# A change to a kernel

A Trainium2 kernel in raw Bass. Each change is traced through the code before it is run; then its result is given, and at the end why.

## The inputs

From the reference program:

~~~python
kernel_name = 'mk_xattn_ffn_d1_seqx_r2_9a7529'
~~~

The reference program's inputs, by name, type and shape:

~~~text
x: float32 [4, 1024, 512]
ctx_1024: float32 [4, 1024, 512]
L0_ffn_weight: float32 [512, 512]
~~~

## The kernel

This version passes the check below. Parts that the changes do not touch are left out, as marked.

~~~python
from contextlib import ExitStack
import concourse.bass as bass
from concourse import mybir
ALU = mybir.AluOpType
ACT = mybir.ActivationFunctionType
AX_X = mybir.AxisListType.X
F32 = mybir.dt.float32
F32R = mybir.dt.float32r
BF16 = mybir.dt.bfloat16
P = 128
B, L, D = 4, 1024, 512
NT = L // P
NC = D // P
HD = D // 2
HALF = L // 2
HT = NT // 2
EPS = 1e-5
QPOS, QNEG = 7.0, -8.0
# ... lines 19 to 41 stand in the diff
def item_of_tile(j, i):
    return next(k for k, (key, first, end) in enumerate(ITEMS) if key == j and first <= P * i < end)
def has_diagonal(k):
    return ITEMS[k][1] == P * ITEMS[k][0]
def diagonals_before(b, k):
    return NT * b + sum(has_diagonal(i) for i in range(k))
def build(nc, x_in, ctx_in, w_in, ident_in, had_in, mask_in, out):
    with ExitStack() as stack:
        def sb(name, shape, dt=F32):
            return stack.enter_context(nc.sbuf_tensor(name, shape, dt))
        def sem(name):
            return stack.enter_context(nc.semaphore(name))
        def bank(name):
            return stack.enter_context(nc.psum_tensor(name, [P, D], F32))
        ps_item = [bank(f"ps_item{i}") for i in range(2)]
        ps_att = [bank(f"ps_att{i}") for i in range(2)]
        ps_ut = bank("ps_ut")
        ps_had = bank("ps_had")
        ps_qt = stack.enter_context(nc.psum_tensor("ps_qt", [P, 2 * D], BF16))
        ps_ffn = bank("ps_ffn")
        ident = sb("ident", [P, P])
        ident_b = sb("ident_b", [P, P], BF16)
# ... lines 64 to 70 stand in the diff
        round_up = sb("round_up", [P, 1])
        eps = sb("eps", [P, 1])
        ones = sb("ones", [P, P])
        w_raw = sb("w_raw", [P, NC, D])
        w_abs = sb("w_abs", [P, NC])
        w_scale = sb("w_scale", [P, NC])
        w_thr = sb("w_thr", [P, NC])
        w_nthr = sb("w_nthr", [P, NC])
        w_below = sb("w_below", [P, NC, D], BF16)
        w_tern = sb("w_tern", [P, NC, D], BF16)
        w_diag = sb("w_diag", [P, NC, P])
        w_t = sb("w_t", [P, NC, D], BF16)
        w_row = sb("w_row", [P, D])
# ... lines 84 to 86 left out
        x_raw = sb("x_raw", [P, NT, D])
        x_hi = sb("x_hi", [P, NT, D], F32R)
        x_lo = sb("x_lo", [P, NT, D], F32R)
        a_hi = sb("a_hi", [P, item_base(NI)], F32R)
        a_lo = sb("a_lo", [P, item_base(NI)], F32R)
        z = sb("z", [P, 4, D])
        u = sb("u", [P, 2, D])
        ut_hi = sb("ut_hi", [P, D], F32R)
        ut_lo = sb("ut_lo", [P, D], F32R)
        junk = sb("junk", [P, D])
        v = sb("v", [P, D])
        qt = sb("qt", [P, NC, P], BF16)
# ... lines 99 to 109 stand in the diff
        h_top = sb("h_top", [P, NT, 2])
# ... lines 111 to 117 stand in the diff
        stored = [sem(f"stored{i}") for i in range(4)]
        item_done = sem("item_done")
        att_done = sem("att_done")
# ... lines 121 to 124 left out
        wt_done = sem("wt_done")
        w_row_sum = sem("w_row_sum")
        kt_hi_done = sem("kt_hi_done")
        w_abs_done = sem("w_abs_done")
        w_diag_done = sem("w_diag_done")
        w_row_done = sem("w_row_done")
# ... lines 131 to 150 stand in the diff
        inv_done = sem("inv_done")
        qt_copied = sem("qt_copied")
        q_scale_done = sem("q_scale_done")
        y_scaled = sem("y_scaled")
        last_y_done = sem("last_y_done")
        w_scale_done = sem("w_scale_done")
        w_thr_done = sem("w_thr_done")
# ... lines 158 to 169 stand in the diff
        kt_chunks = ctx_in.rearrange("b (c p) t -> p (b c) t", p=P)
        w_rows = w_in.rearrange("(k p) i -> p k i", p=P)
# ... lines 172 to 175 left out
        def unit(n):
            half, c = divmod(n, NC)
            return c, slice(HALF * half, HALF * half + HALF)
        def item_parts(k):
            _, first, end = ITEMS[k]
            cols = slice(item_base(k), item_base(k + 1))
            return ps_item[k % 2][:, 0:end - first], a_hi[:, cols], a_lo[:, cols]
# ... lines 183 to 189 stand in the diff
            def load_kt(b, n):
                c, rows = unit(n)
# ... lines 192 to 197 stand in the diff
                for s in range(SLOTS):
                    if not last and s < 2:
                        sp.wait_ge(kt_lo_done[s], NC * b + NC)
# ... lines 201 to 207 stand in the diff
                        store_y(b, s - 3)
                if last:
                    sp.wait_ge(last_y_done, 1)
# ... lines 211 to 232 stand in the diff
            for i in range(4):
                sp.wait_ge(stored[i], 16 * B * NT // 4)
        @block.tensor
        def _(pe):
            def item(b, k):
                j, first, end = ITEMS[k]
                ps = ps_item[k % 2]
                at_start = isinstance(b, int) and b == 0
# ... lines 241 to 244 left out
                if not (at_start and k < 2):
                    pe.wait_ge(item_lo, NI * b + k - 1)
                n = end - first
                steps = [(c, l, r) for l, r in ((kt_hi, kt_hi), (kt_hi, kt_lo), (kt_lo, kt_hi)) for c in range(NC)]
                for n_step, (c, l, r) in enumerate(steps):
                    if at_start and k == 0 and n_step < NC:
                        pe.wait_ge(kt_hi_done, c + 1)
                    elif at_start and k == 0 and n_step < 2 * NC:
                        pe.wait_ge(kt_lo_done[0], c + 1)
# ... lines 254 to 275 stand in the diff
            def hadamard(b, i):
                pe.wait_ge(ut_lo_done, NT * b + i + 1)
                for half in range(2):
                    out_cols = slice(2 * P * half, 2 * P * half + 2 * P)
                    for c in range(2):
                        cols = slice(P * (2 * half + c), P * (2 * half + c) + P)
                        nc.tensor.matmul(had_bank(b, i)[:, out_cols], ut_hi[:, cols], had_r[:, c, :], start=(c == 0), stop=False)
                        last = nc.tensor.matmul(had_bank(b, i)[:, out_cols], ut_lo[:, cols], had_r[:, c, :], start=False,
                                                stop=(c == 1))
                last.then_inc(had_done, 1)
            def transpose_q(b, i):
                pe.wait_ge(v_done, NT * b + i + 1)
                for c in range(NC):
                    last = nc.tensor.transpose(ps_qt[:, P * c:P * c + P], v_low[:, P * c:P * c + P], ident_b[:])
                last.then_inc(qt_done, 1)
            def ffn(b, i):
                pe.wait_ge(qt_copied, NT * b + i + 1)
                pe.wait_ge(y_scaled, NT * b + i)
# ... lines 294 to 344 stand in the diff
        def _(act):
            def split_kt(b, n):
                c, rows = unit(n)
                if not (isinstance(b, int) and b == 0):
                    act.wait_ge(item_done, NI * (b - 1) + (NI if n >= NC else NI - HT))
                act.wait_ge(kt_in[n], 16 * b + 16)
                nc.scalar.copy(kt_hi[:, c, rows], kt_raw[:, c, rows]).then_inc(kt_hi_done, 1)
# ... lines 352 to 371 stand in the diff
            def quantise(b, i):
# ... lines 373 to 429 stand in the diff
        @block.vector
        def _(dve):
            def split_kt(b, n):
                c, rows = unit(n)
                dve.wait_ge(kt_hi_done, NU * b + n + 1)
# ... lines 435 to 453 stand in the diff
            def mean_variance(b, i):
                dve.wait_ge(bn_done, NT * b + i + 1)
                nc.vector.bn_aggr(mv[:, i, :], bn[:, i, :]).then_inc(mv_done, 1)
            def centre_lo(b, i):
                dve.wait_ge(x_hi_done, NT * b + i + 1)
# ... lines 459 to 473 stand in the diff
            def row_scale(b, i):
                at = slice(i, i + 1)
                dve.wait_ge(had_done, NT * b + i + 1)
                nc.vector.tensor_reduce(h_max[:, at], had_bank(b, i)[:], AX_X, ALU.max,
# ... lines 478 to 480 left out
                nc.vector.tensor_scalar(h_top[:, i, 1:2], h_max[:, at], h_top[:, i, 0:1], 1.0 / QPOS, ALU.max,
                                        ALU.mult).then_inc(top_done, 1)
                dve.wait_ge(top_done, NT * b + i + 1)
                nc.vector.reciprocal(h_inv[:, i, :], h_top[:, i, :]).then_inc(inv_done, 1)
            def copy_qt(b, i):
                dve.wait_ge(inv_done, NT * b + i + 1)
                nc.vector.tensor_scalar(q_scale[:, i:i + 1], h_top[:, i, 1:2], h_inv[:, i, 0:1], QMIN, ALU.mult,
                                        ALU.mult).then_inc(q_scale_done, 1)
                dve.wait_ge(qt_done, NT * b + i + 1)
                nc.vector.tensor_scalar(qt[:], ps_qt[:, 0:D].rearrange("p (c t) -> p c t", c=NC), BIAS, QPOS,
                                        ALU.subtract, ALU.min).then_inc(qt_copied, 1)
            def scale_ffn(b, i):
                dve.wait_ge(ffn_done, NT * b + i + 1)
                dve.wait_ge(q_scale_done, NT * b + i + 1)
# ... lines 495 to 565 stand in the diff
                nc.vector.tensor_scalar(w_scale[:, at], w_abs[:, at], 1.0 / D, QMIN, ALU.mult, ALU.max).then_inc(w_scale_done, 1)
                dve.wait_ge(w_scale_done, k + 1)
                nc.vector.tensor_scalar(w_nthr[:, at], w_scale[:, at], -0.5, None, ALU.mult).then_inc(w_thr_done, 1)
                nc.vector.tensor_scalar(w_thr[:, at], w_scale[:, at], 0.5, None, ALU.mult).then_inc(w_thr_done, 1)
                dve.wait_ge(w_thr_done, 2 * k + 2)
                nc.vector.tensor_scalar(w_below[:, k, :], w_raw[:, k, :], w_nthr[:, at], None, ALU.is_lt).then_inc(w_below_done, 1)
            def ternary(k):
# ... lines 573 to 614 stand in the diff
        def _(pool):
# ... lines 616 to 643 stand in the diff
                nc.gpsimd.tensor_scalar(floor_sq[:, at], z_sq[:, at], QMIN * QMIN, D * EPS * QMIN * QMIN, ALU.mult,
                                        ALU.add).then_inc(floor_sq_done, 1)
                pool.wait_ge(floor_sq_done, NT * b + i + 1)
# ... lines 647 to 652 stand in the diff
                    if 1 <= s <= NT:
                        scale_floor(b, s - 1)
# ... lines 655 to 691 stand in the diff
def kernel(x, ctx_1024, L0_ffn_weight):
# ... lines 693 to 696 left out
    had = np.ones((1, 1), np.float32)
    while had.shape[0] < P:
        had = np.block([[had, had], [had, -had]])
# ... lines 700 to 713 left out
~~~

## The check

Each version is built for the chip and then run in the instruction-level simulator with its race detector on. The run must end, and the outputs must be finite and agree with the reference within bounds. A version can fail by a data race, a semaphore race, a deadlock, NaN or inf, wrong values, a read of memory that it has not written, or a refusal by the build. The simulator fills memory that was never written with NaN and refuses most reads of bytes that still belong to an earlier tile.

## Change 1, to the kernel above

~~~diff
--- before.py
+++ after.py
@@ -19,23 +19,16 @@
 QMIN = 1e-5
 BIAS = 192.0
 ROUND = 1.5 * 2.0**23 + 0x4340
-CONSTS = 2 * 16
-POOL_CONSTS = 5
+POOL_CONSTS = 7
 ITEMS = ([(j, P * j, HALF) for j in range(HT - 1)] + [(HT - 1, HALF - P, HALF + P)]
          + [(j, HALF, L) for j in range(HT - 1)] + [(HT - 1, HALF + P, L)] + [(j, P * j, L) for j in range(HT, NT)])
 NI = len(ITEMS)
 SLOTS = NT + 2
-FRONT_A = [[(0, 5), (0, 6)], [(0, 7)], [(0, 9)], [(0, 10)], [(0, 11)], [], [], [],
-           [(1, 0)], [(1, 2), (1, 3)]]
-FRONT_B = [[], [(0, 8)], [], [], [], [], [], [],
-           [(1, 1)], [(1, 4)]]
 EARLY = 5
-UNITS = [[], [], [0], [1], [2, 3], [4], [5, 6], [7], [], []]
-POOL_UNITS = (0, 1, 2, 4, 5, 7)
-FIRST_POOL_UNITS = (4, 5)
+UNITS = [[], [], [0], [1], [2], [3, 4], [5, 6], [7], [], []]
+FIRST_POOL_UNITS = (4, 6, 7)
 NU = 2 * NC
 AHEAD = 2
-CUTS = (5, 3)
 STATS_AHEAD = 5
 def item_base(k):
     return sum(end - first for _, first, end in ITEMS[:k])
@@ -64,7 +57,7 @@
         had = sb("had", [P, P])
         had_r = sb("had_r", [P, 2, 2 * P], F32R)
         mask = sb("mask", [P, P])
-        mean_scales = sb("mean_scales", [P, 2])
+        minus_one = sb("minus_one", [P, 1])
         minus_half = sb("minus_half", [P, 1])
         half_power = sb("half_power", [P, 1])
         one = sb("one", [P, 1])
@@ -99,11 +92,11 @@
         y = sb("y", [P, 4, D])
         bn = sb("bn", [P, NT, 6])
         mv = sb("mv", [P, NT, 2])
-        mean_pm = sb("mean_pm", [P, NT, 2])
+        neg_mean = sb("neg_mean", [P, NT])
         var_eps = sb("var_eps", [P, NT])
         rstd = sb("rstd", [P, NT])
-        x_gain = sb("x_gain", [P, NT])
-        x_shift = sb("x_shift", [P, NT])
+        std = sb("std", [P, NT])
+        gain = sb("gain", [P, NT])
         z_sq = sb("z_sq", [P, NT])
         floor_sq = sb("floor_sq", [P, NT])
         h_max = sb("h_max", [P, NT])
@@ -111,7 +104,8 @@
         h_inv = sb("h_inv", [P, NT, 2])
         q_scale = sb("q_scale", [P, NT])
         mask_in_sem = sem("mask_in_sem")
-        const_in = sem("const_in")
+        ident_in_sem = sem("ident_in_sem")
+        had_in_sem = sem("had_in_sem")
         weight_in = [sem(f"weight_in{k}") for k in range(NC)]
         kt_in = [sem(f"kt_in{n}") for n in range(NU)]
         x_in_sem = [sem(f"x_in{j}") for j in range(NT)]
@@ -131,20 +125,20 @@
         wt_copied = sem("wt_copied")
         item_hi = sem("item_hi")
         x_hi_done = sem("x_hi_done")
+        z_done = sem("z_done")
         sq_done = sem("sq_done")
         ut_hi_done = sem("ut_hi_done")
         v_done = sem("v_done")
         had_r_done = sem("had_r_done")
-        vector_const = sem("vector_const")
         ident_b_done = sem("ident_b_done")
         kt_lo_done = [sem(f"kt_lo_done{half}") for half in range(2)]
         masked = sem("masked")
+        diag_done = sem("diag_done")
         item_lo = sem("item_lo")
         bn_done = sem("bn_done")
         mv_done = sem("mv_done")
         x_lo_done = sem("x_lo_done")
-        z_done = sem("z_done")
-        lower_done = sem("lower_done")
+        u_done = sem("u_done")
         ut_lo_done = sem("ut_lo_done")
         max_done = sem("max_done")
         top_done = sem("top_done")
@@ -158,12 +152,11 @@
         w_below_done = sem("w_below_done")
         w_tern_done = sem("w_tern_done")
         pool_const = sem("pool_const")
-        mean_pm_done = sem("mean_pm_done")
+        neg_mean_done = sem("neg_mean_done")
         var_eps_done = sem("var_eps_done")
         rstd_done = sem("rstd_done")
-        x_affine_done = sem("x_affine_done")
-        x_sum_done = sem("x_sum_done")
-        upper_done = sem("upper_done")
+        std_done = sem("std_done")
+        gain_done = sem("gain_done")
         floor_sq_done = sem("floor_sq_done")
         floor_done = sem("floor_done")
         y_done = sem("y_done")
@@ -183,7 +176,7 @@
         def had_bank(b, i):
             return ps_item[0] if isinstance(b, int) and (b, i) == (B - 1, NT - 1) else ps_had
         v_low = v[:].bitcast(BF16)[:, 0:2 * D:2]
-        wt_banks = [ps_qt[:], ps_had[:].bitcast(BF16)]
+        wt_banks = [ps_qt[:], ps_ffn[:].bitcast(BF16)]
         block = stack.enter_context(nc.Block())
         @block.sync
         def _(sp):
@@ -192,6 +185,8 @@
                 sp.dma_start(kt_raw[:, c:c + 1, rows], kt_chunks[:, bass.ds(NC * b + c, 1), rows]).then_inc(kt_in[n], 16)
             def load_x(b, j):
                 sp.dma_start(x_raw[:, j:j + 1, :], x_rows[:, bass.ds(NT * b + j, 1), :]).then_inc(x_in_sem[j], 16)
+            def load_w(k):
+                sp.dma_start(w_raw[:, k:k + 1, :], w_rows[:, k:k + 1, :]).then_inc(weight_in[k], 16)
             def store_y(b, i):
                 sp.dma_start(out_rows[:, bass.ds(NT * b + i, 1), :], y[:, i % 4:i % 4 + 1, :]).then_inc(stored[i % 4], 16)
             def batch(b, last):
@@ -201,7 +196,7 @@
                         for n in range(NC * s, NC * s + NC):
                             load_kt(b + 1, n)
                     if not last and s < NT:
-                        sp.wait_ge(z_done, NT * b + s + 1)
+                        sp.wait_ge(x_lo_done, NT * b + s + 1)
                         load_x(b + 1, s)
                     if s >= 3:
                         sp.wait_ge(y_done, NT * b + s - 2)
@@ -211,22 +206,21 @@
                 else:
                     sp.wait_ge(y_done, NT * b + NT)
                 store_y(b, NT - 1)
-            def load_w(k):
-                sp.dma_start(w_raw[:, k:k + 1, :], w_rows[:, k:k + 1, :]).then_inc(weight_in[k], 16)
             for n in range(NC):
                 load_kt(0, n)
             load_x(0, 0)
             sp.dma_start(mask[:], mask_in).then_inc(mask_in_sem, 16)
+            sp.dma_start(ident[:], ident_in).then_inc(ident_in_sem, 16)
             load_x(0, 1)
             for n in range(NC, NU):
                 load_kt(0, n)
             for j in range(2, 4):
                 load_x(0, j)
-            sp.dma_start(ident[:], ident_in).then_inc(const_in, 16)
-            sp.dma_start(had[:], had_in).then_inc(const_in, 16)
+            sp.dma_start(had[:], had_in).then_inc(had_in_sem, 16)
+            load_x(0, 4)
             for k in range(NC):
                 load_w(k)
-            for j in range(4, NT):
+            for j in range(5, NT):
                 load_x(0, j)
             for b in range(B):
                 batch(b, b == B - 1)
@@ -254,22 +248,23 @@
                     last = nc.tensor.matmul(ps[:, 0:n], l[:, c, P * j:P * j + P], r[:, c, first:end],
                                             start=(n_step == 0), stop=(n_step == len(steps) - 1))
                 last.then_inc(item_done, 1)
-            def attention(b, i, steps):
-                if steps[0] == 0:
+            def attention(b, i, first, end):
+                if first == 0:
                     pe.wait_ge(item_lo, NI * b + max(item_of_tile(j, i) for j in range(i + 1)) + 1)
                     pe.wait_ge(x_lo_done, NT * b + i + 1)
-                for n in range(*steps):
+                    if not (isinstance(b, int) and b == 0 and i < 2):
+                        pe.wait_ge(sq_done, NT * b + i - 1)
+                for n in range(first, end):
                     j = n // 3
                     k = item_of_tile(j, i)
                     at = item_base(k) + P * i - ITEMS[k][1]
                     l, r = ((a_hi, x_hi), (a_hi, x_lo), (a_lo, x_hi))[n % 3]
                     last = nc.tensor.matmul(ps_att[i % 2][:], l[:, at:at + P], r[:, j, :],
                                             start=(n == 0), stop=(n == 3 * i + 2))
-                if n == 3 * i + 2:
+                if end == 3 * i + 3:
                     last.then_inc(att_done, 1)
             def transpose_u(b, i):
-                pe.wait_ge(upper_done, NT * b + i + 1)
-                pe.wait_ge(lower_done, NT * b + i + 1)
+                pe.wait_ge(u_done, 2 * (NT * b + i + 1))
                 for c in range(NC):
                     last = nc.tensor.transpose(ps_ut[:, P * c:P * c + P], u[:, i % 2, P * c:P * c + P], ident[:])
                 last.then_inc(ut_done, 1)
@@ -294,51 +289,84 @@
                 for c in range(NC):
                     last = nc.tensor.matmul(ps_ffn[:], qt[:, c, :], w_t[:, c, :], start=(c == 0), stop=(c == NC - 1))
                 last.then_inc(ffn_done, 1)
-            def front(b, items, last):
-                for off, k in items:
-                    if not (last and off):
-                        item(b + off, k)
+            def weight_row():
+                pe.wait_ge(w_diag_done, NC)
+                pe.wait_ge(pool_const, POOL_CONSTS)
+                for k in range(NC):
+                    last = nc.tensor.matmul(ps_ffn[:, P * k:P * k + P], ones[:], w_diag[:, k, :], start=True, stop=True)
+                last.then_inc(w_row_sum, 1)
+            def weight_transposes():
+                pe.wait_ge(ident_b_done, 1)
+                pe.wait_ge(w_tern_done, NC)
+                for c in range(NC):
+                    if c == 2:
+                        pe.wait_ge(w_row_done, 1)
+                    for k in range(NC):
+                        last = nc.tensor.transpose(wt_banks[c // 2][:, D * (c % 2) + P * k:D * (c % 2) + P * k + P],
+                                                   w_tern[:, k, P * c:P * c + P], ident_b[:])
+                    if c % 2:
+                        last.then_inc(wt_done, 1)
             def batch(b, last):
-                for s in range(SLOTS):
-                    total = 3 * (s + 1)
-                    cuts = (total - sum(CUTS), total - CUTS[1], total) if 2 <= s < NT else (total, total, total)
-                    if s == 0:
-                        attention(b, s, (0, total))
-                    front(b, FRONT_A[s], last)
-                    if 0 < s < NT:
-                        attention(b, s, (0, cuts[0]))
-                    if 1 <= s <= NT:
-                        transpose_u(b, s - 1)
-                    if s == NT and last:
-                        hadamard(b, s - 1)
-                    if 2 <= s < NT:
-                        attention(b, s, (cuts[0], cuts[1]))
-                    if s >= 2:
-                        transpose_q(b, s - 2)
-                    if 2 <= s < NT:
-                        attention(b, s, (cuts[1], cuts[2]))
-                    front(b, FRONT_B[s], last)
-                    if 1 <= s < NT or (s == NT and not last):
-                        hadamard(b, s - 1)
-                    if s >= 2:
-                        ffn(b, s - 2)
+                first = isinstance(b, int) and b == 0
+                attention(b, 0, 0, 3)
+                item(b, 5)
+                item(b, 6)
+                item(b, 7)
+                attention(b, 1, 0, 6)
+                if first:
+                    pe.wait_ge(ident_in_sem, 16)
+                transpose_u(b, 0)
+                item(b, 8)
+                if first:
+                    weight_row()
+                    pe.wait_ge(had_r_done, 4)
+                hadamard(b, 0)
+                transpose_u(b, 1)
+                item(b, 9)
+                attention(b, 2, 0, 3)
+                if first:
+                    weight_transposes()
+                    pe.wait_ge(wt_copied, 2)
+                transpose_q(b, 0)
+                attention(b, 2, 3, 9)
+                hadamard(b, 1)
+                ffn(b, 0)
+                for i in range(3, 5):
+                    transpose_u(b, i - 1)
+                    item(b, i + 7)
+                    attention(b, i, 0, i + 1)
+                    transpose_q(b, i - 2)
+                    attention(b, i, i + 1, 3 * i + 3)
+                    hadamard(b, i - 1)
+                    ffn(b, i - 2)
+                for i in range(5, NT):
+                    attention(b, i, 0, 2)
+                    transpose_u(b, i - 1)
+                    attention(b, i, 2, 2 + i)
+                    transpose_q(b, i - 2)
+                    attention(b, i, 2 + i, 3 * i + 3)
+                    hadamard(b, i - 1)
+                    ffn(b, i - 2)
+                transpose_u(b, NT - 1)
+                if not last:
+                    item(b + 1, 0)
+                    transpose_q(b, NT - 2)
+                    hadamard(b, NT - 1)
+                    item(b + 1, 1)
+                    ffn(b, NT - 2)
+                    item(b + 1, 2)
+                    transpose_q(b, NT - 1)
+                    item(b + 1, 3)
+                    ffn(b, NT - 1)
+                    item(b + 1, 4)
+                else:
+                    transpose_q(b, NT - 2)
+                    hadamard(b, NT - 1)
+                    ffn(b, NT - 2)
+                    transpose_q(b, NT - 1)
+                    ffn(b, NT - 1)
             for k in range(EARLY):
                 item(0, k)
-            pe.wait_ge(const_in, CONSTS)
-            pe.wait_ge(ident_b_done, 1)
-            pe.wait_ge(w_tern_done, NC)
-            for c in range(NC):
-                for k in range(NC):
-                    last = nc.tensor.transpose(wt_banks[c // 2][:, D * (c % 2) + P * k:D * (c % 2) + P * k + P],
-                                               w_tern[:, k, P * c:P * c + P], ident_b[:])
-                if c % 2:
-                    last.then_inc(wt_done, 1)
-            pe.wait_ge(w_diag_done, NC)
-            pe.wait_ge(vector_const, 3)
-            for k in range(NC):
-                last = nc.tensor.matmul(ps_ffn[:, P * k:P * k + P], ones[:], w_diag[:, k, :], start=True, stop=True)
-            last.then_inc(w_row_sum, 1)
-            pe.wait_ge(had_r_done, 4)
             for b in range(B):
                 batch(b, b == B - 1)
         @block.scalar
@@ -352,20 +380,21 @@
             def item(b, k):
                 ps, hi, _ = item_parts(k)
                 j = ITEMS[k][0]
-                act.wait_ge(rstd_done, NT * b + j + 1)
                 if has_diagonal(k):
-                    act.wait_ge(masked, diagonals_before(b, k) + 1)
+                    act.wait_ge(diag_done, diagonals_before(b, k) + 1)
                 else:
                     act.wait_ge(item_done, NI * b + k + 1)
                 nc.scalar.activation(hi, ps, ACT.Copy, scale=rstd[:, j:j + 1]).then_inc(item_hi, 1)
             def centre_hi(b, i):
-                act.wait_ge(mean_pm_done, NT * b + i + 1)
+                act.wait_ge(neg_mean_done, NT * b + i + 1)
                 nc.scalar.activation(x_hi[:, i, :], x_raw[:, i, :], ACT.Identity,
-                                     bias=mean_pm[:, i, 0:1]).then_inc(x_hi_done, 1)
-            def square(b, i):
-                act.wait_ge(z_done, NT * b + i + 1)
-                nc.scalar.activation(junk[:], z[:, i % 4, :], ACT.Square, bias=mean_pm[:, i, 0:1],
-                                     accum_out=z_sq[:, i:i + 1]).then_inc(sq_done, 1)
+                                     bias=neg_mean[:, i:i + 1]).then_inc(x_hi_done, 1)
+            def keep_z(b, i):
+                act.wait_ge(att_done, NT * b + i + 1)
+                if not (isinstance(b, int) and b == 0 and i < 4):
+                    act.wait_ge(y_done, NT * b + i - 3)
+                nc.scalar.activation(z[:, i % 4, :], ps_att[i % 2][:], ACT.Identity, bias=mv[:, i, 0:1]).then_inc(z_done, 1)
+                nc.scalar.activation(junk[:], ps_att[i % 2][:], ACT.Square, accum_out=z_sq[:, i:i + 1]).then_inc(sq_done, 1)
             def split_u(b, i):
                 act.wait_ge(ut_done, NT * b + i + 1)
                 nc.scalar.copy(ut_hi[:], ps_ut[:]).then_inc(ut_hi_done, 1)
@@ -373,57 +402,85 @@
                 act.wait_ge(inv_done, NT * b + i + 1)
                 nc.scalar.activation(v[:], had_bank(b, i)[:], ACT.Identity, bias=round_up[:],
                                      scale=h_inv[:, i, 1:2]).then_inc(v_done, 1)
-            def front(b, items, last):
-                for off, k in items:
-                    if not (last and off):
-                        item(b + off, k)
-            def batch(b, last):
-                for s in range(SLOTS):
-                    if 1 <= s <= NT:
-                        square(b, s - 1)
-                    if s == NT and last:
-                        split_u(b, s - 1)
-                    if s >= 2:
-                        quantise(b, s - 2)
-                    if s + AHEAD < NT:
-                        centre_hi(b, s + AHEAD)
-                    if s >= NT and not last:
-                        centre_hi(b + 1, s - NT)
-                    front(b, FRONT_A[s], last)
-                    if 1 <= s < NT or (s == NT and not last):
-                        split_u(b, s - 1)
-                    if not last:
-                        for n in UNITS[s]:
-                            split_kt(b + 1, n)
-                    front(b, FRONT_B[s], last)
-            for n in range(NU):
-                split_kt(0, n)
             def weight_sum(k):
                 act.wait_ge(weight_in[k], 16)
                 nc.scalar.activation(w_below[:, k, :], w_raw[:, k, :], ACT.Abs, accum_out=w_abs[:, k:k + 1]).then_inc(w_abs_done, 1)
+            def weight_diagonals():
+                act.wait_ge(w_scale_done, NC)
+                for k in range(NC):
+                    nc.scalar.mul(w_diag[:, k, :], ident[:], w_scale[:, k:k + 1]).then_inc(w_diag_done, 1)
+            def copy_w_row():
+                act.wait_ge(w_row_sum, 1)
+                nc.scalar.copy(w_row[:], ps_ffn[:]).then_inc(w_row_done, 1)
+            def copy_wt(half):
+                act.wait_ge(wt_done, half + 1)
+                nc.scalar.copy(w_t[:, 2 * half:2 * half + 2, :].rearrange("p c o -> p (c o)"), wt_banks[half]).then_inc(wt_copied, 1)
+            def batch(b, last):
+                first = isinstance(b, int) and b == 0
+                keep_z(b, 0)
+                centre_hi(b, 2)
+                item(b, 5)
+                item(b, 6)
+                if first:
+                    weight_diagonals()
+                centre_hi(b, 3)
+                item(b, 7)
+                keep_z(b, 1)
+                split_u(b, 0)
+                if first:
+                    copy_w_row()
+                item(b, 8)
+                centre_hi(b, 4)
+                split_u(b, 1)
+                quantise(b, 0)
+                item(b, 9)
+                if first:
+                    copy_wt(0)
+                    copy_wt(1)
+                if not last:
+                    split_kt(b + 1, 0)
+                keep_z(b, 2)
+                for i in range(3, NT):
+                    quantise(b, i - 2)
+                    split_u(b, i - 1)
+                    if i + AHEAD < NT:
+                        centre_hi(b, i + AHEAD)
+                    if i < 5:
+                        item(b, i + 7)
+                    if not last:
+                        for n in UNITS[i]:
+                            split_kt(b + 1, n)
+                    keep_z(b, i)
+                quantise(b, NT - 2)
+                split_u(b, NT - 1)
+                if not last:
+                    centre_hi(b + 1, 0)
+                    item(b + 1, 0)
+                    quantise(b, NT - 1)
+                    centre_hi(b + 1, 1)
+                    for k in range(1, EARLY):
+                        item(b + 1, k)
+                else:
+                    quantise(b, NT - 1)
+            for n in range(NU):
+                split_kt(0, n)
+            act.wait_ge(ident_in_sem, 16)
+            nc.scalar.copy(ident_b[:], ident[:]).then_inc(ident_b_done, 1)
             item(0, 0)
             centre_hi(0, 0)
             item(0, 1)
             item(0, 2)
+            centre_hi(0, 1)
+            item(0, 3)
             weight_sum(0)
             weight_sum(1)
-            item(0, 3)
-            centre_hi(0, 1)
+            item(0, 4)
             weight_sum(2)
             weight_sum(3)
-            item(0, 4)
-            act.wait_ge(const_in, CONSTS)
+            act.wait_ge(had_in_sem, 16)
             for at, sign in ((had_r[:, 0, 0:P], 1.0), (had_r[:, 0, P:2 * P], 1.0), (had_r[:, 1, 0:P], 1.0),
                              (had_r[:, 1, P:2 * P], -1.0)):
                 nc.scalar.activation(at, had[:], ACT.Copy, scale=sign).then_inc(had_r_done, 1)
-            act.wait_ge(w_scale_done, NC)
-            for k in range(NC):
-                nc.scalar.mul(w_diag[:, k, :], ident[:], w_scale[:, k:k + 1]).then_inc(w_diag_done, 1)
-            for half in range(2):
-                act.wait_ge(wt_done, half + 1)
-                nc.scalar.copy(w_t[:, 2 * half:2 * half + 2, :].rearrange("p c o -> p (c o)"), wt_banks[half]).then_inc(wt_copied, 1)
-            act.wait_ge(w_row_sum, 1)
-            nc.scalar.copy(w_row[:], ps_ffn[:]).then_inc(w_row_done, 1)
             act.wait_ge(pool_const, POOL_CONSTS)
             for b in range(B):
                 batch(b, b == B - 1)
@@ -435,19 +492,22 @@
                 nc.vector.tensor_tensor(kt_lo[:, c, rows], kt_raw[:, c, rows], f32(kt_hi[:, c, rows]),
                                         ALU.subtract).then_inc(kt_lo_done[n // NC], 1)
             def mask_item(b, k):
-                if has_diagonal(k):
-                    ps = item_parts(k)[0]
-                    dve.wait_ge(item_done, NI * b + k + 1)
-                    nc.vector.tensor_tensor(ps[:, 0:P], ps[:, 0:P], mask[:], ALU.mult).then_inc(masked, 1)
+                ps = item_parts(k)[0]
+                dve.wait_ge(item_done, NI * b + k + 1)
+                nc.vector.tensor_tensor(ps[:, 0:P], ps[:, 0:P], mask[:], ALU.mult).then_inc(masked, 1)
+            def add_diagonal(b, k):
+                ps = item_parts(k)[0]
+                j = ITEMS[k][0]
+                dve.wait_ge(masked, diagonals_before(b, k) + 1)
+                dve.wait_ge(gain_done, NT * b + j + 1)
+                nc.vector.scalar_tensor_tensor(out=ps[:, 0:P], in0=ident[:], scalar=gain[:, j:j + 1], in1=ps[:, 0:P],
+                                               op0=ALU.mult, op1=ALU.add).then_inc(diag_done, 1)
             def split_item(b, k):
                 ps, hi, lo = item_parts(k)
                 j = ITEMS[k][0]
                 dve.wait_ge(item_hi, NI * b + k + 1)
                 nc.vector.scalar_tensor_tensor(out=lo, in0=ps, scalar=rstd[:, j:j + 1], in1=f32(hi), op0=ALU.mult,
                                                op1=ALU.subtract).then_inc(item_lo, 1)
-            def item(b, k):
-                mask_item(b, k)
-                split_item(b, k)
             def statistics(b, i):
                 dve.wait_ge(x_in_sem[i], 16 * b + 16)
                 nc.vector.bn_stats(bn[:, i, :], x_raw[:, i, :]).then_inc(bn_done, 1)
@@ -459,15 +519,11 @@
                 nc.vector.scalar_tensor_tensor(out=x_lo[:, i, :], in0=x_raw[:, i, :], scalar=mv[:, i, 0:1],
                                                in1=f32(x_hi[:, i, :]), op0=ALU.subtract,
                                                op1=ALU.subtract).then_inc(x_lo_done, 1)
-            def residual(b, i):
+            def butterfly(b, i):
+                ps = ps_att[i % 2]
                 dve.wait_ge(att_done, NT * b + i + 1)
-                dve.wait_ge(x_sum_done, NT * b + i + 1)
-                nc.vector.tensor_tensor(z[:, i % 4, :], ps_att[i % 2][:], x_raw[:, i, :], ALU.add).then_inc(z_done, 1)
-            def lower_half(b, i):
-                dve.wait_ge(z_done, NT * b + i + 1)
-                nc.vector.scalar_tensor_tensor(out=u[:, i % 2, 0:HD], in0=z[:, i % 4, 0:HD],
-                                               scalar=mean_pm[:, i, 1:2], in1=z[:, i % 4, HD:D],
-                                               op0=ALU.subtract, op1=ALU.add).then_inc(lower_done, 1)
+                nc.vector.tensor_tensor(u[:, i % 2, 0:HD], ps[:, 0:HD], ps[:, HD:D], ALU.add).then_inc(u_done, 1)
+                nc.vector.tensor_tensor(u[:, i % 2, HD:D], ps[:, 0:HD], ps[:, HD:D], ALU.subtract).then_inc(u_done, 1)
             def split_u(b, i):
                 dve.wait_ge(ut_hi_done, NT * b + i + 1)
                 nc.vector.tensor_tensor(ut_lo[:], ps_ut[:], f32(ut_hi[:]), ALU.subtract).then_inc(ut_lo_done, 1)
@@ -495,71 +551,6 @@
                 dve.wait_ge(stored[i % 4], 16 * (2 * b + i // 4))
                 nc.vector.scalar_tensor_tensor(out=y[:, i % 4, :], in0=ps_ffn[:], scalar=q_scale[:, i:i + 1],
                                                in1=w_row[:], op0=ALU.mult, op1=ALU.mult).then_inc(y_scaled, 1)
-            late_item = FRONT_B[NT][0][1]
-            def batch(b, last):
-                for s in range(SLOTS):
-                    i = s + STATS_AHEAD
-                    items_a = [(b + off, k) for off, k in FRONT_A[s] if not (last and off)]
-                    items_b = [(b + off, k) for off, k in FRONT_B[s] if not (last and off)]
-                    if s == 0:
-                        residual(b, s)
-                        lower_half(b, s)
-                    if s == SLOTS - 1 and not last:
-                        split_item(b + 1, late_item)
-                    if s >= 2:
-                        row_scale(b, s - 2)
-                    if s == NT and last:
-                        split_u(b, s - 1)
-                    if s >= 3:
-                        scale_ffn(b, s - 3)
-                    for item_of in items_a[:1]:
-                        mask_item(*item_of)
-                    if s and not last:
-                        for n in UNITS[s - 1]:
-                            if n not in POOL_UNITS:
-                                split_kt(b + 1, n)
-                    if s + AHEAD < NT:
-                        centre_lo(b, s + AHEAD)
-                    if s >= NT and not last:
-                        centre_lo(b + 1, s - NT)
-                    for item_of in items_a[:1]:
-                        split_item(*item_of)
-                    for item_of in items_a[1:]:
-                        mask_item(*item_of)
-                    if i < NT:
-                        statistics(b, i)
-                    elif s < NT and not last:
-                        statistics(b + 1, i - NT)
-                    for item_of in items_a[1:]:
-                        split_item(*item_of)
-                    if i < NT:
-                        mean_variance(b, i)
-                    elif s < NT and not last:
-                        mean_variance(b + 1, i - NT)
-                    if s == 1:
-                        residual(b, s)
-                        lower_half(b, s)
-                    if 1 <= s < NT or (s == NT and not last):
-                        split_u(b, s - 1)
-                    if s >= 2:
-                        copy_qt(b, s - 2)
-                    if 2 <= s < NT:
-                        residual(b, s)
-                        lower_half(b, s)
-                    if s == NT and not last:
-                        mask_item(b + 1, late_item)
-                    else:
-                        for item_of in items_b:
-                            mask_item(*item_of)
-                            split_item(*item_of)
-                scale_ffn(b, NT - 1)
-                if last:
-                    i = NT - 1
-                    dve.wait_ge(y_scaled, NT * b + i + 1)
-                    nc.vector.tensor_tensor(y[:, i % 4, :], y[:, i % 4, :], z[:, i % 4, :], ALU.add).then_inc(last_y_done, 1)
-            nc.vector.memset(mean_scales[:, 0:1], -1.0).then_inc(vector_const, 1)
-            nc.vector.memset(mean_scales[:, 1:2], 2.0).then_inc(vector_const, 1)
-            nc.vector.memset(ones[:], 1.0).then_inc(vector_const, 1)
             def below(k):
                 at = slice(k, k + 1)
                 dve.wait_ge(w_abs_done, k + 1)
@@ -573,42 +564,129 @@
                 dve.wait_ge(w_below_done, k + 1)
                 nc.vector.scalar_tensor_tensor(out=w_tern[:, k, :], in0=w_raw[:, k, :], scalar=w_thr[:, k:k + 1],
                                                in1=w_below[:, k, :], op0=ALU.is_gt, op1=ALU.subtract).then_inc(w_tern_done, 1)
+            def ahead(b, i, last):
+                if i < NT:
+                    statistics(b, i)
+                    mean_variance(b, i)
+                elif i < NT + EARLY and not last:
+                    statistics(b + 1, i - NT)
+                    mean_variance(b + 1, i - NT)
+            def batch(b, last):
+                first = isinstance(b, int) and b == 0
+                butterfly(b, 0)
+                ahead(b, STATS_AHEAD, last)
+                centre_lo(b, 2)
+                split_item(b, 5)
+                if first:
+                    below(0)
+                    below(1)
+                    ternary(0)
+                split_item(b, 6)
+                if first:
+                    below(2)
+                    below(3)
+                    ternary(1)
+                centre_lo(b, 3)
+                split_item(b, 7)
+                butterfly(b, 1)
+                ahead(b, STATS_AHEAD + 1, last)
+                if first:
+                    ternary(2)
+                split_u(b, 0)
+                if first:
+                    ternary(3)
+                mask_item(b, 8)
+                add_diagonal(b, 8)
+                split_item(b, 8)
+                row_scale(b, 0)
+                split_u(b, 1)
+                ahead(b, STATS_AHEAD + 2, last)
+                mask_item(b, 9)
+                add_diagonal(b, 9)
+                centre_lo(b, 4)
+                split_item(b, 9)
+                copy_qt(b, 0)
+                butterfly(b, 2)
+                for i in range(3, NT):
+                    row_scale(b, i - 2)
+                    scale_ffn(b, i - 3)
+                    split_u(b, i - 1)
+                    if i + AHEAD < NT:
+                        centre_lo(b, i + AHEAD)
+                    if i < 5:
+                        mask_item(b, i + 7)
+                        add_diagonal(b, i + 7)
+                    ahead(b, i + STATS_AHEAD, last)
+                    if i < 5:
+                        split_item(b, i + 7)
+                    copy_qt(b, i - 2)
+                    butterfly(b, i)
+                row_scale(b, NT - 2)
+                if not last:
+                    scale_ffn(b, NT - 3)
+                    split_u(b, NT - 1)
+                    centre_lo(b + 1, 0)
+                    mask_item(b + 1, 0)
+                    add_diagonal(b + 1, 0)
+                    split_item(b + 1, 0)
+                    copy_qt(b, NT - 2)
+                    row_scale(b, NT - 1)
+                    mask_item(b + 1, 1)
+                    add_diagonal(b + 1, 1)
+                    centre_lo(b + 1, 1)
+                    split_item(b + 1, 1)
+                    scale_ffn(b, NT - 2)
+                    mask_item(b + 1, 2)
+                    add_diagonal(b + 1, 2)
+                    split_item(b + 1, 2)
+                    copy_qt(b, NT - 1)
+                    mask_item(b + 1, 3)
+                    add_diagonal(b + 1, 3)
+                    split_item(b + 1, 3)
+                    scale_ffn(b, NT - 1)
+                    split_item(b + 1, 4)
+                else:
+                    i = NT - 1
+                    split_u(b, i)
+                    scale_ffn(b, NT - 3)
+                    copy_qt(b, NT - 2)
+                    row_scale(b, i)
+                    scale_ffn(b, NT - 2)
+                    copy_qt(b, i)
+                    scale_ffn(b, i)
+                    dve.wait_ge(y_scaled, NT * b + i + 1)
+                    nc.vector.tensor_tensor(y[:, i % 4, :], y[:, i % 4, :], z[:, i % 4, :], ALU.add).then_inc(last_y_done, 1)
             for n in range(NC):
                 split_kt(0, n)
-            statistics(0, 0)
-            mean_variance(0, 0)
-            statistics(0, 1)
-            mean_variance(0, 1)
+            for j in range(2):
+                statistics(0, j)
+                mean_variance(0, j)
             for n in range(NC, NU):
                 if n not in FIRST_POOL_UNITS:
                     split_kt(0, n)
             dve.wait_ge(mask_in_sem, 16)
-            item(0, 0)
+            dve.wait_ge(ident_in_sem, 16)
+            mask_item(0, 0)
+            add_diagonal(0, 0)
+            statistics(0, 2)
+            mean_variance(0, 2)
+            split_item(0, 0)
             centre_lo(0, 0)
             mask_item(0, 1)
-            statistics(0, 2)
-            split_item(0, 1)
-            mean_variance(0, 2)
-            mask_item(0, 2)
+            add_diagonal(0, 1)
             statistics(0, 3)
             mean_variance(0, 3)
+            split_item(0, 1)
+            mask_item(0, 2)
+            add_diagonal(0, 2)
+            centre_lo(0, 1)
             split_item(0, 2)
-            below(0)
-            ternary(0)
             mask_item(0, 3)
-            below(1)
-            split_item(0, 3)
-            ternary(1)
-            centre_lo(0, 1)
-            below(2)
-            ternary(2)
-            split_item(0, 4)
-            below(3)
-            ternary(3)
+            add_diagonal(0, 3)
             statistics(0, 4)
             mean_variance(0, 4)
-            dve.wait_ge(const_in, CONSTS)
-            nc.vector.tensor_copy(ident_b[:], ident[:]).then_inc(ident_b_done, 1)
+            split_item(0, 3)
+            split_item(0, 4)
             for b in range(B):
                 batch(b, b == B - 1)
         @block.gpsimd
@@ -616,28 +694,19 @@
             def norm(b, i):
                 at = slice(i, i + 1)
                 pool.wait_ge(mv_done, NT * b + i + 1)
-                nc.gpsimd.tensor_scalar(mean_pm[:, i, :], mean_scales[:], mv[:, i, 0:1], None, ALU.mult).then_inc(mean_pm_done, 1)
                 nc.gpsimd.tensor_tensor(var_eps[:, at], mv[:, i, 1:2], eps[:], ALU.add).then_inc(var_eps_done, 1)
+                nc.gpsimd.tensor_tensor(neg_mean[:, at], mv[:, i, 0:1], minus_one[:], ALU.mult).then_inc(neg_mean_done, 1)
                 pool.wait_ge(var_eps_done, NT * b + i + 1)
                 nc.gpsimd.tensor_tensor(rstd[:, at], var_eps[:, at], minus_half[:], ALU.pow).then_inc(rstd_done, 1)
                 pool.wait_ge(rstd_done, NT * b + i + 1)
-                nc.gpsimd.tensor_tensor(x_gain[:, at], rstd[:, at], one[:], ALU.add).then_inc(x_affine_done, 1)
-                nc.gpsimd.tensor_tensor(x_shift[:, at], rstd[:, at], mv[:, i, 0:1], ALU.mult).then_inc(x_affine_done, 1)
+                nc.gpsimd.tensor_tensor(std[:, at], var_eps[:, at], rstd[:, at], ALU.mult).then_inc(std_done, 1)
+                pool.wait_ge(std_done, NT * b + i + 1)
+                nc.gpsimd.tensor_tensor(gain[:, at], std[:, at], one[:], ALU.add).then_inc(gain_done, 1)
             def split_kt(b, n):
                 c, rows = unit(n)
                 pool.wait_ge(kt_hi_done, NU * b + n + 1)
                 nc.gpsimd.tensor_tensor(kt_lo[:, c, rows], kt_raw[:, c, rows], f32(kt_hi[:, c, rows]),
                                         ALU.subtract).then_inc(kt_lo_done[n // NC], 1)
-            def x_sum(b, i):
-                at = slice(i, i + 1)
-                pool.wait_ge(x_lo_done, NT * b + i + 1)
-                pool.wait_ge(x_affine_done, 2 * (NT * b + i + 1))
-                nc.gpsimd.tensor_scalar(x_raw[:, i, :], x_raw[:, i, :], x_gain[:, at], x_shift[:, at], ALU.mult,
-                                        ALU.subtract).then_inc(x_sum_done, 1)
-            def upper_half(b, i):
-                pool.wait_ge(z_done, NT * b + i + 1)
-                nc.gpsimd.tensor_tensor(u[:, i % 2, HD:D], z[:, i % 4, 0:HD], z[:, i % 4, HD:D],
-                                        ALU.subtract).then_inc(upper_done, 1)
             def scale_floor(b, i):
                 at = slice(i, i + 1)
                 pool.wait_ge(sq_done, NT * b + i + 1)
@@ -647,6 +716,7 @@
                 nc.gpsimd.tensor_tensor(h_top[:, i, 0:1], floor_sq[:, at], half_power[:], ALU.pow).then_inc(floor_done, 1)
             def add_z(b, i):
                 pool.wait_ge(y_scaled, NT * b + i + 1)
+                pool.wait_ge(z_done, NT * b + i + 1)
                 nc.gpsimd.tensor_tensor(y[:, i % 4, :], y[:, i % 4, :], z[:, i % 4, :], ALU.add).then_inc(y_done, 1)
             def batch(b, last):
                 for s in range(SLOTS):
@@ -655,37 +725,29 @@
                     i = s + STATS_AHEAD - 1
                     if s and i < NT:
                         norm(b, i)
-                    elif NT <= i and s <= NT and not last:
+                    elif NT <= i < NT + EARLY and not last:
                         norm(b + 1, i - NT)
-                    if s + AHEAD < NT:
-                        x_sum(b, s + AHEAD)
-                    if s >= NT and not last:
-                        x_sum(b + 1, s - NT)
                     if s >= 3:
                         add_z(b, s - 3)
                     if s and not last:
                         for n in UNITS[s - 1]:
-                            if n in POOL_UNITS:
-                                split_kt(b + 1, n)
-                    if s < NT:
-                        upper_half(b, s)
+                            split_kt(b + 1, n)
                 if not last:
                     add_z(b, NT - 1)
             nc.gpsimd.memset(minus_half[:], -0.5).then_inc(pool_const, 1)
             nc.gpsimd.memset(half_power[:], 0.5).then_inc(pool_const, 1)
             nc.gpsimd.memset(one[:], 1.0).then_inc(pool_const, 1)
+            nc.gpsimd.memset(minus_one[:], -1.0).then_inc(pool_const, 1)
             nc.gpsimd.memset(round_up[:], ROUND).then_inc(pool_const, 1)
             nc.gpsimd.memset(eps[:], EPS).then_inc(pool_const, 1)
+            nc.gpsimd.memset(ones[:], 1.0).then_inc(pool_const, 1)
             pool.wait_ge(pool_const, POOL_CONSTS)
-            pool.wait_ge(vector_const, 2)
             norm(0, 0)
             norm(0, 1)
             for n in FIRST_POOL_UNITS:
                 split_kt(0, n)
             norm(0, 2)
             norm(0, 3)
-            x_sum(0, 0)
-            x_sum(0, 1)
             norm(0, 4)
             for b in range(B):
                 batch(b, b == B - 1)
~~~

### Trace

1. Hunks in order.
 - Constants: `CONSTS`, `FRONT_A/B`, `POOL_UNITS` and `CUTS` go. `POOL_CONSTS = 7`, `FIRST_POOL_UNITS = (4, 6, 7)`, and `UNITS` is re-cut.
 - Buffers: `mean_scales`, `mean_pm`, `x_gain` and `x_shift` become `minus_one`, `neg_mean`, `std` and `gain`.
 - Semaphores: `diag_done`, `u_done`, `neg_mean_done`, `std_done`, `gain_done`, `ident_in_sem` and `had_in_sem` arrive. `wt_banks[1]` moves from `ps_had` to `ps_ffn`.
 - SP: load order changes, and x reload now waits on `x_lo_done`.
 - PE: flat schedule; attention waits on `sq_done`; weight work moves into batch 0.
 - ACT: `keep_z` reads `ps_att` twice, and weight copies move.
 - DVE: `add_diagonal` and `butterfly` are new; `residual` and `lower_half` go.
 - Pool: `x_sum` and `upper_half` go, and `norm` makes `gain`.

2. Arithmetic. Formerly z = att + x(1+rstd) - mean·rstd. Now the diagonal block gains std+1 with std = var_eps·rstd, and ACT scales by rstd, giving 1+rstd on the diagonal. Multiplied by x - mean this gives att + (1+rstd)(x-mean); `bias=mv[:, i, 0:1]` restores the mean, so z agrees. `z_sq` squares the unbiased PSUM value, equal to the old (z-mean)². The intended u halves also equal the old ones.

3. Items: NI = 12, with diagonals 0,1,2,3,8,9,10,11, eight per batch. Are `masked` and `diag_done` complete? The startup does 0 to 3, the batch does 8, 9, then 10 and 11 at i=3,4, and the tail does b+1 items 0 to 3. The counts match `diagonals_before(b, k) + 1`. `add_diagonal` waits on `masked` before rereading the bank. Its inputs are `ident` in SBUF and `ps` in PSUM, one PSUM tensor input, fp32 output: legal.

4. ACT item lost its `rstd_done` wait. Diagonal items wait on `diag_done`, which follows `gain_done`, which follows rstd of that key. Items 4 to 7 use keys 0 to 3, whose diagonals ACT already waited for. Closed.

5. Do the next batch's statistics overwrite live values? At DVE slot i=3, `ahead(b, 8)` writes mv[0] for b+1. ACT reads mv[0] in `keep_z(b,0)`, and DVE has since waited on `item_hi` for item 5, which ACT issues later. At i=7 it writes mv[4]; DVE has waited on `ut_hi_done` for tile 6, and ACT's `split_u(6)` follows `keep_z(5)`. Pool norms at s=4..8 cover b+1 tiles 0..4, as DVE does at i=3..7. For gain[0] to gain[4], the earlier diagonal reads precede `mv_done` in DVE's FIFO. Closed.

6. x_raw reload: statistics and centre_hi precede centre_lo through `x_hi_done`, and SP waits on `x_lo_done`. No later reader of x_raw remains. Next-batch x_hi[0] is written after `keep_z(b,7)` waited on `att_done`, so its PE readers are finished.

7. ps_att reuse. Attention 2 waits on `sq_done >= NT*b + 1`, covering ACT's reads of tile 0. DVE's reads are covered by the earlier `transpose_u(b,0)`, which waits on `u_done >= 2*(NT*b+1)`. For tile 5, transpose_u(3) has already been issued behind its own wait. For b+1 tile 0, transpose_u(7) comes first. Closed.

8. Weights in batch 0. `weight_row` writes ps_ffn and ACT copies it out. Transposes c=2,3 into ps_ffn wait on `w_row_done`, and `wt_copied >= 2` precedes transpose_q(0) and ffn(0). DVE runs ternary(3) after split_u(0), whose PE producer transpose_u(0) lies before the weight waits, so there is no cycle. `ones` is counted: seven memsets, threshold seven. `ident_b`, `had_r` and `ident` each have a wait on PE or upstream.

9. Deadlock at the tail: PE item(b+1,2) needs item_lo of item 0; DVE reaches that before `copy_qt(b,6)`. PE item(b+1,3) needs item 1's split, which precedes scale_ffn(6). PE ffn(7) needs copy_qt(7), which DVE places after split 2. PE issued item 2 before that. No cycle. Lines 241 to 244, which guard item(b+1, 0), are left out.

10. kt_lo: at start PE's counted waits on `kt_lo_done[0]` c+1 concern units 0..3, all on DVE. DVE does unit 5 and Pool does 4, 6, 7, all eight covered. In later batches all units are on Pool. ACT's unit 4 at i=5 waits for all twelve items, and PE issued item 11 at i=4.

11. `butterfly` operands: `ps = ps_att[i % 2]`, then `nc.vector.tensor_tensor(u[:, i % 2, 0:HD], ps[:, 0:HD], ps[:, HD:D], ALU.add)`. in0 is columns 0..255 of a PSUM bank, in1 is columns 256..511 of the same PSUM bank. Is that allowed? The Trainium skill's PSUM page says a VectorE instruction may take at most one tensor input from PSUM; with two, the second is read as zeros and no error is raised. Neither input is a pointer scalar or a match pair, so no exemption applies. The subtract line has the same fault. The removed code read z from SBUF in both halves, with only one PSUM operand in `residual`. This holds in every tile of every batch. If a builder enforces the operand rule, the kernel never runs. If silicon behaviour were modelled, u would be ps_low in both halves and the row quantisation wrong.

12. Same tile, second question: does anything order ACT's reads of ps_att with DVE's? `keep_z` waits only on `att_done` (and an older `y_done`), and `butterfly` waits only on `att_done`. Both start on tile 0 when it reaches 1 and read the same bank and quadrants. The PSUM page counts ACT-read with DVE-read as PSUM_COLLISION. Thus a bank conflict is also open, met only at run time. Read against read may escape a detector that looks at data alone.

13. Remaining reuse: u has two slots, and butterfly(2) into slot 0 follows tile 0's transpose through the ut_hi chain. z slot reuse waits `y_done >= NT*b+i-3`. The final DVE add reads z[3] after `ut_hi_done` of tile 7, which ACT issues after keep_z(7). Closed.

14. Weighing: the schedule and counts hold. The operand rule is broken at `butterfly` on every schedule and comes up while instructions are being built, before the step 12 collision or wrong values could show. The forecast is a build refusal over the two PSUM inputs; the doubt is whether the builder checks this rule, since the chip itself reports nothing.

Verdict before the run: the build refuses it (chance of passing: 27 in 100).

### Result

The version was refused by the build.

~~~text
AssertionError: tensor_tensor: in0 and in1 cannot both be in PSUM; an instruction reads at most one non-scalar input from PSUM (copy one to SBUF first)
  line 487, in build: @block.vector
  line 691, in _: batch(b, b == B - 1)
  line 576, in batch: butterfly(b, 0)
  line 525, in butterfly: nc.vector.tensor_tensor(u[:, i % 2, 0:HD], ps[:, 0:HD], ps[:, HD:D], ALU.add).then_inc(u_done, 1)
~~~

## Trying a fix

Step 11 found this: the message's `in0` and `in1` are the two halves of `ps` in `butterfly(b, 0)`, line 525; the subtract would fail likewise. The repair takes one operand of the sum and both of the difference from `z`, removes its mean from the sum, and waits for both `keep_z` instructions, closing step 12.

~~~diff
--- before.py
+++ after.py
@@ -523,6 +523,10 @@
                 ps = ps_att[i % 2]
                 dve.wait_ge(att_done, NT * b + i + 1)
-                nc.vector.tensor_tensor(u[:, i % 2, 0:HD], ps[:, 0:HD], ps[:, HD:D], ALU.add).then_inc(u_done, 1)
-                nc.vector.tensor_tensor(u[:, i % 2, HD:D], ps[:, 0:HD], ps[:, HD:D], ALU.subtract).then_inc(u_done, 1)
+                dve.wait_ge(z_done, NT * b + i + 1)
+                dve.wait_ge(sq_done, NT * b + i + 1)
+                nc.vector.scalar_tensor_tensor(out=u[:, i % 2, 0:HD], in0=z[:, i % 4, HD:D], scalar=mv[:, i, 0:1],
+                                               in1=ps[:, 0:HD], op0=ALU.subtract, op1=ALU.add).then_inc(u_done, 1)
+                nc.vector.tensor_tensor(u[:, i % 2, HD:D], z[:, i % 4, 0:HD], z[:, i % 4, HD:D],
+                                        ALU.subtract).then_inc(u_done, 1)
             def split_u(b, i):
                 dve.wait_ge(ut_hi_done, NT * b + i + 1)
~~~

The sum reads one PSUM tensor and the difference none; the mean is subtracted once in the first and cancels in the second. `u_done` still rises by two per tile. DVE now waits for `keep_z(b, i)`, whose ACT predecessors need only DVE work placed before `butterfly(b, i)`, so no cycle appears. The `z` slot stays held until `y_done`. The remaining doubt is a fault in the new schedule or in left-out guards that the refusal hid. Chance of passing: 77 in 100.

The patched version passed the check.

The run confirms that the build accepts the new operands and that the patched version ends without a reported race or deadlock and within bounds; it was not run on a chip. The patch cures the fault. The `sq_done` wait keeps ACT and DVE apart on the `ps_att` bank. It gives up the overlap of `butterfly` with both `keep_z` reads, and three of its four direct PSUM operands: only the `in1` of the sum is still read from PSUM. No run tested that wait alone.

## Why change 1 failed

One VectorE instruction may read at most one non-scalar input from PSUM. The PSUM page of the Trainium skill gives this limit, and the builder asserts it. Before the change, `residual` paired its PSUM operand with `x_raw` in SBUF, and both halves of u were computed from `z` in SBUF.

On a chip. The build refuses this version, so no program exists and nothing reaches a chip.

The trace in hindsight. The forecast of a refusal was right. Step 11 decided it; step 14 left open whether the builder enforces the limit, and the assertion settles that. Step 9 left the guard of item(b+1, 0) to lines not printed. Step 12's open bank conflict was not reached in the refused version, and in the patched version the waits on `z_done` and `sq_done` close it. The refusal itself tests none of the schedule, value or reuse claims in steps 2 to 10 and 13; the patched version passed with that schedule in place.

To carry over. When a change makes a VectorE two-input instruction read a matmul result directly, check the memory of each non-scalar input: at most one may be in PSUM. If the other then comes from an SBUF copy, check the wait on that copy's writer.
